# A change to a kernel

A Trainium2 kernel in raw Bass. Each change is traced through the code before it is run; then its result is given, and at the end why.

## The inputs

From the reference program:

~~~python
kernel_name = 'mk_vit_tower_postln_d4_tok_img1024_r4_d58ed1'
~~~

The reference program's inputs, by name, type and shape:

~~~text
x: float32 [32, 3, 96, 96]
L0_tok_W_lin: float32 [256, 768]
L0_tok_b_lin: float32 [256]
L0_tok_class_token: float32 [1, 1, 256]
L0_tok_position_embeddings: float32 [1, 37, 256]
L0_attn_w_attn: float32 [256, 768]
L0_attn_b_attn: float32 [768]
L0_attn_w_proj: float32 [256, 256]
L0_attn_b_proj: float32 [256]
L0_ffn_w1: float32 [1024, 256]
L0_ffn_b1: float32 [1024]
L0_ffn_w2: float32 [256, 1024]
L0_ffn_b2: float32 [256]
L1_attn_Wq: float32 [256, 512]
L1_attn_Wk: float32 [256, 512]
L1_attn_Wv: float32 [256, 512]
L1_attn_Wa: float32 [256, 512]
L1_attn_ba: float32 [512]
L1_attn_Wo: float32 [512, 256]
L1_attn_gamma: float32 [256]
L1_attn_beta: float32 [256]
L1_ffn_w1: float32 [256, 1024]
L1_ffn_b1: float32 [1024]
L1_ffn_w2: float32 [1024, 256]
L1_ffn_b2: float32 [256]
L2_attn_W_qkv: float32 [768, 256]
L2_attn_b_qkv: float32 [768]
L2_attn_W_o: float32 [256, 256]
L2_attn_b_o: float32 [256]
L2_ffn_router_kernel_DE: float32 [256, 8]
L2_ffn_kernel_gating_EDF: float32 [8, 256, 512]
L2_ffn_kernel_up_EDF: float32 [8, 256, 512]
L2_ffn_kernel_down_EFD: float32 [8, 512, 256]
L3_attn_w_down_q: float32 [128, 256]
L3_attn_w_down_kv: float32 [128, 256]
L3_attn_w_up_q: float32 [1024, 128]
L3_attn_w_up_k: float32 [1024, 128]
L3_attn_w_up_v: float32 [1024, 128]
L3_attn_w_out: float32 [256, 1024]
L3_attn_ln_scale: float32 [256]
L3_attn_ln_bias: float32 [256]
L3_ffn_clip_x: float32 [1]
L3_ffn_clip_down: float32 [1]
L3_ffn_w_gate: float32 [704, 256]
L3_ffn_w_up: float32 [704, 256]
L3_ffn_w_down: float32 [256, 704]
~~~

## The kernel

This version passes the check below. Parts that the changes do not touch are left out, as marked.

~~~python
import concourse.bass as bass
from concourse import mybir
from contextlib import ExitStack
F32 = mybir.dt.float32
F32R = mybir.dt.float32r
BF16 = mybir.dt.bfloat16
I32 = mybir.dt.int32
U32 = mybir.dt.uint32
ALU = mybir.AluOpType
ACT = mybir.ActivationFunctionType
AX = mybir.AxisListType
B, T, D = 32, 37, 256
PER = 3
R = PER * T
NT = -(-B // PER)
KD = D // 128
# ... lines 17 to 31 left out
def after(eng, sem, n):
    if not isinstance(n, int) or n > 0:
        eng.wait_ge(sem, n)
# ... lines 35 to 47 left out
class Core:
    def __init__(self, nc, dram):
        self.nc, self.dram = nc, dram
        sb = nc.alloc_sbuf_tensor
# ... lines 52 to 60 left out
        self.psum = nc.alloc_psum_tensor("psum", [128, 8, 512], F32)
        self.loaded = {}
    def bank(self, n):
        return self.psum[:, n, :]
    def weights(self, stage, parts):
        at, views, loads = [0, 0], {}, []
        for name, rows, n, small in parts:
# ... lines 68 to 91 left out
def load_next(sp, loads, sem):
    for dst, src in loads:
        sp.dma_start(dst, src).then_inc(sem, 16)
# ... lines 95 to 100 left out
def cols(ap, n, w):
    return ap.rearrange("p (n w) -> p n w", n=n, w=w)
# ... lines 103 to 105 left out
        mm = core.nc.tensor.matmul(out, left[a], right[b], start=first and n == 0, stop=last and n == len(passes) - 1)
    return mm
def embed(core, weights, tables, mine, next_loads, next_sem):
    nc, X = core.nc, core.X
    nf = 6
    RING = 4
    with ExitStack() as stack:
        st = Stage(core, stack, "embed")
        sb = lambda n, s, d=F32: stack.enter_context(nc.sbuf_tensor(n, s, d))
# ... lines 115 to 122 left out
        with nc.Block() as block:
            @block.sync
            def _(sp):
                for n, c in enumerate(THIRDS):
                    sp.dma_start(wl[:, c], wl_dram[:, c]).then_inc(w_in[n], 16)
                for t in range(NT):
                    after(sp, low, t - RING + 1)
                    sp.dma_start(ring[:, t % RING], core.dram["patches"][t]).then_inc(patches_in[t % RING], 16)
# ... lines 131 to 133 left out
            def _(pool):
# ... lines 135 to 137 left out
                load_next(pool, next_loads, next_sem)
            @block.scalar
            def _(act):
                for t in range(NT):
                    if t == 0:
                        for n, c in enumerate(THIRDS):
                            act.wait_ge(w_in[n], 16)
                            nc.scalar.activation(wp[0][:, c], wl[:, c], ACT.Copy).then_inc(w_high, 1)
                    act.wait_ge(patches_in[t % RING], 16 * (t // RING + 1))
                    after(act, y_ps, t - 1)
                    nc.scalar.activation(xp[0][:, t % 2], ring[:, t % RING], ACT.Copy).then_inc(high, 1)
# ... lines 149 to 183 left out
IMGS = 6
UNITS = [(u, list(range(2 * u, min(2 * u + 2, NT))), list(range(IMGS * u, min(IMGS * u + IMGS, B)))) for u in range(-(-B // IMGS))]
NU = len(UNITS)
NP = B // 2
PR = 64 + T
# ... lines 189 to 191 left out
def v_phases(units, phase=1):
    return len([1 for u, f in V_PHASES if u < units - 1 or (u == units - 1 and f <= phase)])
def pairs_of(units):
    return min(3 * units, NP)
def head_of(cq, e):
    return 8 * (cq % 2) + 2 * (cq // 2) + e
def pair_attention(core, name, w, mine, next_loads, next_sem, scale, prep=None, route=None):
    nc, X = core.nc, core.X
    NC2 = 2 * R
    S0, PTB, OB, M1, M2 = 0, 4, 5, 6, 7
# ... lines 202 to 204 left out
    with ExitStack() as stack:
        st = Stage(core, stack, name)
        sb = lambda n, s, d=F32: stack.enter_context(nc.sbuf_tensor(f"{name}_{n}", s, d))
        xT = sb("xT", [128, 2, KD, NC2])
# ... lines 209 to 222 left out
        (xT_ps, xT_done, q_ps, q_done, k_ps, k_done, v_ps, v_done, s_ps, shifted, exp_done, pt_ps, pt_done, o_ps, o_done,
         oT_ps, oT_done, y_ps, z_done, var_ready, norm_done, xb_done, zeroed, set_up) = st.sems(
# ... lines 225 to 236 left out
        def width(u):
            return len(UNITS[u][2]) * T
        def at(img):
            return (img % IMGS) * T
        with nc.Block() as block:
            @block.sync
            def _(sp):
                load_next(sp, next_loads, next_sem)
                if route:
                    sp.wait_ge(blank_set, 1)
                    sp.dma_start(core.dram["expert_sums"][SUMS:SUMS + B * T, :].rearrange("(p n) d -> p n d", p=2 * T),
                                 blank[:2 * T].unsqueeze(1).broadcast_to([2 * T, B // 2, D])).then_inc(blank_out, 16)
                    for u in range(NU - 1):
                        sp.wait_ge(norm_done, u + 1)
                        for table, sem in (("expert_rows", route.rows_out), ("expert_sums", route.sums_out)):
                            by_row = core.dram[table][2 * u * R:2 * (u + 1) * R, :].rearrange("(t p) d -> p t d", p=R)
                            for rows in (slice(0, 96), slice(96, R)):
                                sp.dma_start(by_row[rows], X[rows, 2 * u:2 * (u + 1), :]).then_inc(sem, 16)
                    sp.wait_ge(blank_out, 16)
# ... lines 256 to 293 left out
            def _(act):
                act.wait_ge(mine[0], mine[1])
                def x_T(u):
                    act.wait_ge(xT_ps, u + 1)
                    after(act, v_ps, v_phases(u - 1))
                    tiles = UNITS[u][1]
                    if len(tiles) == 2:
                        nc.scalar.activation(xT[:, u % 2].rearrange("p c (t r) -> p c t r", t=2),
                                             core.bank(M1)[:, 0:4 * R].rearrange("p (t c r) -> p c t r", t=2, c=KD), ACT.Copy).then_inc(xT_done, 1)
                    else:
                        nc.scalar.activation(xT[:, u % 2, :, 0:2 * T], cols(core.bank(M1)[:, 0:KD * R], KD, R)[:, :, T:R], ACT.Copy).then_inc(xT_done, 1)
# ... lines 305 to 320 left out
                def exps(s):
                    act.wait_ge(shifted, s + 1)
                    nc.scalar.activation(P[:PR, s % 2, :, 0:T], P[:PR, s % 2, :, 0:T], ACT.Exp, scale=scale).then_inc(exp_done, 1)
                def p_T(s, half):
                    act.wait_ge(pt_ps, 2 * s + half + 1)
                    after(act, o_ps, s - 1)
                    nc.scalar.activation(PT[:PR, s % 2, 4 * half:4 * half + 4].rearrange("p n (b q) -> p n b q", b=2),
                                         cols(core.bank(PTB)[:PR, 0:512], 4, 128).rearrange("p n (b q) -> p n b q", b=2)[:, :, :, 0:T], ACT.Copy).then_inc(pt_done, 1)
# ... lines 329 to 337 left out
                for s in range(STEPS):
# ... lines 339 to 353 left out
                    if route and s == NP:
                        for b in range(ROUTED // 2):
                            act.wait_ge(rt_ps, b + 1)
                            bank = core.bank(M1 if b == 3 else S0 + b)
                            nc.scalar.activation(route.XT[:, :, 2 * b * R:2 * (b + 1) * R].rearrange("p c (t r) -> p c t r", t=2),
                                                 bank[:, 0:2 * KD * R].rearrange("p (t c r) -> p c t r", t=2, c=KD), ACT.Copy).then_inc(rt_done, 1)
                    if prep and 12 <= s < 16:
                        i, part = (s - 12) // 2, prep.quarters[s - 12]
                        act.wait_ge(p_scales, 1)
                        nc.scalar.activation(part, part, ACT.Copy, bias=ROUND, scale=prep.inv[:, i:i + 1]).then_inc(p_scaled, 1)
            @block.vector
            def _(dve):
# ... lines 366 to 369 left out
                nc.vector.tensor_copy(mask[:PR], w["pair_mask"].unsqueeze(1).broadcast_to([PR, 4, T])).then_inc(set_up, 1)
                nc.vector.memset(core.bank(OB)[:PR, 0:272], 1.0).then_inc(set_up, 1)
                def shift(s):
                    dve.wait_ge(s_ps, s + 1)
# ... lines 374 to 377 left out
                    nc.vector.tensor_tensor(P[:PR, s % 2].rearrange("p (j h) k -> p j h k", j=4)[:, :, :, 0:T], scores,
                                            peaks.unsqueeze(3).broadcast_to([PR, 4, 4, T]), ALU.subtract).then_inc(shifted, 1)
                def normalise(s):
# ... lines 381 to 386 left out
                    nc.vector.tensor_tensor(O[:PR, s % 2].rearrange("p c (e d) -> p c e d", e=2),
                                            o[:, :, 0:32].rearrange("p c (e d) -> p c e d", e=2),
                                            r.unsqueeze(3).broadcast_to([PR, 8, 2, 16]), ALU.mult).then_inc(o_done, 1)
                def v_out(u, phase):
# ... lines 391 to 394 left out
                    for e in range(2):
                        rows = slice(64 * e, 64 * e + T)
# ... lines 397 to 400 left out
                def residual(u):
# ... lines 402 to 405 left out
                    nc.vector.tensor_tensor(z[:R, p, 0:n], cols(core.bank(M2)[:R, 0:n * D], n, D), xb[:R, p, 0:n], ALU.add).then_inc(z_done, 1)
# ... lines 407 to 415 left out
                for s in range(STEPS):
# ... lines 417 to 429 left out
                    if prep and s == 3:
                        dve.wait_ge(next_sem, 16 * len(next_loads))
# ... lines 432 to 447 left out
            def _(pe):
                pe.wait_ge(mine[0], mine[1])
                def x_T(u):
# ... lines 451 to 455 left out
                    mm.then_inc(xT_ps, 1)
# ... lines 457 to 463 left out
                def q_project(u):
                    pe.wait_ge(xT_done, u + 1)
                    after(pe, v_done, v_phases(u))
                    project(u, core.bank(M2), 0, q_ps)
                def k_project(u):
                    pe.wait_ge(xT_done, u + 1)
# ... lines 470 to 483 left out
                def score(s):
# ... lines 485 to 491 left out
                    for c in range(2):
                        for b in range(2):
                            a = at(2 * s + b)
                            for j in range(4):
                                rows = slice(32 * j, 32 * j + 32)
# ... lines 497 to 499 left out
                    mm.then_inc(s_ps, 1)
                def p_T(s, half):
                    pe.wait_ge(exp_done, s + 1)
# ... lines 503 to 528 left out
                def o_project(u):
                    pe.wait_ge(oT_done, pairs_of(u + 1))
                    pe.wait_ge(q_done, min(u + 3, NU))
# ... lines 532 to 538 left out
                def routed_T():
                    pe.wait_ge(shifted, NP)
                    pe.wait_ge(v_done, v_phases(NU, 0))
# ... lines 542 to 549 left out
                def routed_logits(first, last):
                    pe.wait_ge(rt_done, last // 2)
                    pe.wait_ge(next_sem, 16 * len(next_loads))
# ... lines 553 to 560 left out
                for s in range(STEPS):
# ... lines 562 to 568 left out
                    if 1 <= s <= NP:
                        p_T(s - 1, 0)
                    if u + 1 < NU:
# ... lines 572 to 579 left out
                    if 1 <= s <= NP:
                        p_T(s - 1, 1)
                    if u + 1 < NU and s % 3 == 0:
# ... lines 583 to 585 left out
                    if u + 1 < NU and s % 3 == 2 and images_of(u + 1, 1):
                        v_project(u + 1, 1)
                    if 1 <= s <= NP:
                        values(s - 1)
                    if route and s == NP:
# ... lines 591 to 593 left out
                o_project(NU - 1)
        st.clear()
def latent_attention(core, w, mine, next_loads, next_sem, scale, prep, lead):
    nc, X = core.nc, core.X
    NC2 = 2 * R
    S0, PTB, UB, M1, M2, M3 = 0, 2, 3, 5, 6, 7
    NQK, RING = 8, 12
    FIRST_BANKS = (0, 1, 3, 4)
    with ExitStack() as stack:
        st = Stage(core, stack, "L3")
        sb = lambda n, s, d=F32: stack.enter_context(nc.sbuf_tensor(f"L3_{n}", s, d))
        xin = lead.xin
        xT = sb("xT", [128, 2, KD, NC2])
# ... lines 607 to 613 stand in the diff
        mx, rc = sb("mx", [128, 2, 16]), sb("rc", [128, 2, 16])
        OT = sb("OT", [128, 8, RING * T])
# ... lines 616 to 624 stand in the diff
        wuq, wuk, wuv = w["L3_wuq"], w["L3_wuk"], w["L3_wuv"]
        wo = cols(w["L3_wo"], 8, D)
# ... lines 627 to 632 stand in the diff
            return slice(img % IMGS * T, (img % IMGS + 1) * T)
        TILE_AT = {4: 0, 5: 1, 7: 2, 8: 3, 10: 4, 11: 5, 13: 6, 14: 7, 15: 8, 16: 9}
        def projected(s):
            return sum(at <= s for at in TILE_AT)
        def pairs_for(t):
            return min((PER * t + PER - 1) // 2, NP - 1) + 1
        def turns(s):
            u, k = unit_of(s), s % 3
            return [(u + 1, n) for n in ((0, 1, 2), (3, 4, 5), (6, 7))[k]] if u + 1 < NU else []
# ... lines 642 to 648 stand in the diff
                    n = len(UNITS[u][1])
                    after(pool, xT_ps, u)
                    pool.wait_ge(pvar, u)
                    nc.gpsimd.tensor_tensor(prs[:R, 0:n], pmv[:R, 0:n, 1], core.eps[:R].broadcast_to([R, n]), ALU.add)
                    pool.drain()
                    nc.gpsimd.tensor_tensor(prs[:R, 0:n], prs[:R, 0:n], core.nhalf[:R, 0:n], ALU.pow)
                    pool.drain()
                    for m, t in enumerate(UNITS[u][1]):
                        last = nc.gpsimd.tensor_scalar(xin[:R, m], X[:R, t, :], pmv[:R, m, 0:1], prs[:R, m:m + 1], ALU.subtract, ALU.mult)
                    last.then_inc(x_staged, 1)
                def combine(u, n):
                    i, e = NQK * u + n, slice(0, width(u))
                    pool.wait_ge(turned, i + 1)
                    after(pool, s_ps, pairs_of(u - 1))
                    dst, a, b = (qT if n < 4 else kT)[:, u % 2, n % 4], by_cos[:, i % 2], by_sin[:, i % 2]
                    nc.gpsimd.tensor_tensor(dst[:, 0, e], a[:, 0, e], b[:, 1, e], ALU.subtract)
                    nc.gpsimd.tensor_tensor(dst[:, 1, e], a[:, 1, e], b[:, 0, e], ALU.add).then_inc(rotated, 1)
                def normalise(s):
                    pool.wait_ge(sum_ready, s + 1)
                    nc.gpsimd.tensor_tensor(P[:PR, s % 2, :, 0:T], P[:PR, s % 2, :, 0:T], rc[:PR, s % 2].unsqueeze(2).broadcast_to([PR, 16, T]),
                                            ALU.mult).then_inc(p_ready, 1)
                def norm(u):
                    p, n = u % 2, len(UNITS[u][1])
# ... lines 672 to 676 left out
                    for m, t in enumerate(UNITS[u][1]):
# ... lines 678 to 684 left out
                for s in range(NP + 1):
                    u, k = unit_of(s), s % 3
# ... lines 687 to 689 left out
                    if s < NP:
# ... lines 691 to 693 left out
                    if k == 0 and u + 2 < NU:
# ... lines 695 to 697 left out
                norm(NU - 2)
                norm(NU - 1)
            @block.scalar
            def _(act):
                act.wait_ge(mine[0], mine[1])
# ... lines 703 to 709 stand in the diff
                        dst = xT[:, u % 2, c, 0:width(u)]
                        if n == 2:
                            a, d = src[:, :, c, :], dst.rearrange("p (t r) -> p t r", t=2)
                        else:
                            a, d = src[:, 0, c, T:R], dst
                        last = nc.scalar.activation(d, a, ACT.Identity, bias=w["L3_bias"][:, c:c + 1], scale=w["L3_scale"][:, c:c + 1])
                    last.then_inc(xT_done, 1)
# ... lines 717 to 726 stand in the diff
                    nc.scalar.activation(U[:, half], core.psum[:, UB:UB + 2, 0:8 * T], ACT.Copy).then_inc(u_done, 1)
                def exps(s):
                    act.wait_ge(shifted, s + 1)
                    nc.scalar.activation(P[:PR, s % 2, :, 0:T], P[:PR, s % 2, :, 0:T], ACT.Exp, scale=scale).then_inc(exp_done, 1)
                def p_T(s, half):
                    act.wait_ge(pt_ps, 2 * s + half + 1)
                    after(act, u_ps, 2 * (s - 1))
                    nc.scalar.activation(PT[:PR, s % 2, 4 * half:4 * half + 4].rearrange("p n (b q) -> p n b q", b=2),
                                         cols(core.bank(PTB)[:PR, 0:512], 4, 128).rearrange("p n (b q) -> p n b q", b=2)[:, :, :, 0:T], ACT.Copy).then_inc(pt_done, 1)
                def o_T(s, half):
                    at = 2 * s % RING * T
                    act.wait_ge(o_ps, 2 * s + half + 1)
                    after(act, y_ps, (2 * s + 1 - RING) // PER + 1)
                    nc.scalar.activation(OT[:, 4 * half:4 * half + 4, at:at + 2 * T], cols(core.bank(M3)[:, 0:8 * T], 4, 2 * T), ACT.Copy).then_inc(oT_done, 1)
                x_T(0)
# ... lines 742 to 749 stand in the diff
                        p_T(s - 1, 0)
                    if s < NP:
                        exps(s)
                    if k == 2 and u + 2 < NU:
                        x_T(u + 2)
                    if s >= 1:
                        p_T(s - 1, 1)
                    if k == 2 and u + 2 < NU:
                        c_out(u + 2)
                    if s >= 1:
# ... lines 760 to 767 stand in the diff
                        act.wait_ge(p_scales, 1)
                        for part, i in prep.thirds(s - 8):
                            last = nc.scalar.activation(part, part, ACT.Copy, bias=ROUND, scale=prep.inv[:, i:i + 1])
                        last.then_inc(p_scaled, 1)
            @block.vector
            def _(dve):
                def input_stats(u):
                    after(dve, x_staged, u - 1)
                    for m, t in enumerate(UNITS[u][1]):
                        nc.vector.bn_stats(pstat[:R, m], X[:R, t, :])
                    dve.drain()
                    for m in range(len(UNITS[u][1])):
                        last = nc.vector.bn_aggr(pmv[:R, m], pstat[:R, m])
                    last.then_inc(pvar, 1)
                def turn(u, n):
                    i, k = NQK * u + n, len(UNITS[u][2])
                    bank = core.bank(M1 if u else FIRST_BANKS[n % 4])
                    src = cols(bank[:, 0:2 * NC2], 2, NC2)[:, :, 0:k * T].rearrange("p h (i t) -> p h i t", i=k)
                    dve.wait_ge(qk_ps, i + 1)
                    after(dve, rotated, i - 1)
# ... lines 788 to 790 left out
                    last.then_inc(turned, 1)
                def shift(s):
                    dve.wait_ge(s_ps, s + 1)
                    peaks = mx[:PR, s % 2].rearrange("p (j h) -> p j h", j=2)
# ... lines 795 to 797 left out
                    nc.vector.tensor_tensor(P[:PR, s % 2].rearrange("p (j h) k -> p j h k", j=2)[:, :, :, 0:T], scores,
                                            peaks.unsqueeze(3).broadcast_to([PR, 2, 8, T]), ALU.subtract).then_inc(shifted, 1)
                def sums(s):
                    dve.wait_ge(exp_done, s + 1)
                    after(dve, p_ready, s - 1)
                    nc.vector.tensor_reduce(rc[:PR, s % 2], P[:PR, s % 2, :, 0:T], AX.X, ALU.add)
                    dve.drain()
                    nc.vector.reciprocal(rc[:PR, s % 2], rc[:PR, s % 2]).then_inc(sum_ready, 1)
                def residual(t):
# ... lines 807 to 810 left out
                    nc.vector.scalar_tensor_tensor(z[:R, p, m], X[:R, t, :], 2.0, core.bank(M2)[:R, 0:D], ALU.mult, ALU.add).then_inc(z_done, 1)
# ... lines 812 to 824 left out
                for s in range(NP + 1):
# ... lines 826 to 839 left out
                    if k == 2 and u + 3 < NU:
                        input_stats(u + 3)
                    if s == 5:
                        dve.wait_ge(next_sem, 16 * len(next_loads))
# ... lines 844 to 855 left out
                    if s >= NP - 1:
# ... lines 857 to 866 left out
            def _(pe):
                pe.wait_ge(mine[0], mine[1])
                def x_T(u):
                    after(pe, x_staged, u)
                    after(pe, xT_done, min(u, 1))
                    after(pe, oT_done, 2 * (3 * (u - 2) + 1))
                    for m, t in enumerate(UNITS[u][1]):
                        for c in range(KD):
                            mm = nc.tensor.transpose(core.bank(M3)[:, (m * KD + c) * R:(m * KD + c + 1) * R], xin[:R, m, c * 128:(c + 1) * 128],
                                                     core.ident[:R, :R])
                    mm.then_inc(xT_ps, 1)
# ... lines 878 to 884 stand in the diff
                                                  start=kd == 0, stop=kd == KD - 1)
                    mm.then_inc(c_ps, 1)
                def up(u, n):
                    i, g = NQK * u + n, n % 4
                    pe.wait_ge(c_done, u + 1)
                    after(pe, turned, i if u else i - 3)
                    bank = core.bank(M1 if u else FIRST_BANKS[n % 4])
                    wu = wuq if n < 4 else wuk
                    for h in range(2):
# ... lines 894 to 911 stand in the diff
                    pe.wait_ge(rotated, NQK * (u + 1))
                    after(pe, shifted, s)
                    if rows2:
                        pe.wait_ge(half_ps, s + 1)
                    for g in range(4):
                        for b in range(2):
                            for h in range(2):
                                for j in range(2):
                                    rows = slice(64 * rows2 + 32 * j, 64 * rows2 + 32 * j + 32)
                                    at = (4 * rows2 + g) * T
                                    mm = nc.tensor.matmul(core.bank(S0 + j)[64 * b:64 * b + T, at:at + T],
                                                          qT[rows, u % 2, g, h, own(2 * s + b)], kT[rows, u % 2, g, h, own(2 * s + b)],
                                                          start=h == 0, stop=h == 1)
                    mm.then_inc(s_ps if rows2 else half_ps, 1)
                def p_T(s, half):
                    pe.wait_ge(p_ready, s + 1)
                    after(pe, pt_done, 2 * s + half)
                    for i in range(4):
                        cq = 4 * half + i
                        mm = nc.tensor.transpose(core.bank(PTB)[:PR, 128 * i:128 * i + PR],
                                                 P[:PR, s % 2, 2 * cq:2 * cq + 2].rearrange("p e k -> p (e k)")[:, 0:PR], core.ident[:PR, :PR])
# ... lines 933 to 944 stand in the diff
                    pe.wait_ge(u_done, 2 * s + half + 1)
                    after(pe, oT_done, 2 * s + half)
                    for i in range(4):
                        for e in range(2):
                            head = 2 * (4 * half + i) + e
                            mm = nc.tensor.matmul(core.bank(M3)[64 * e:64 * e + 64, 2 * i * T:2 * (i + 1) * T], wuv[:, 64 * head:64 * (head + 1)],
                                                  U[:, half, e, 2 * i * T:2 * (i + 1) * T], start=True, stop=True)
                    mm.then_inc(o_ps, 1)
# ... lines 953 to 959 stand in the diff
                    first = min(PER * t, B - PER) % RING * T
                    for c in range(8):
                        mm = nc.tensor.matmul(core.bank(M2)[:R, 0:D], OT[:, c, first:first + R], wo[:, c, :], start=c == 0, stop=c == 7)
                    mm.then_inc(y_ps, 1)
                def weights_T(i):
                    s, b, used = prep.ROUNDS[i]
                    pe.wait_ge(p_quantised, 3)
                    if used is None:
                        pe.wait_ge(turned, NQK * NU)
                    elif used < 0:
                        pe.wait_ge(shifted, NP)
                    else:
                        pe.wait_ge(pT_done, used + 1)
                    for dst, src in prep.pieces(i, core.bank(b)):
                        rows = src.shape[0]
                        mm = nc.tensor.transpose(dst, src, core.identb[:rows, :rows])
                    mm.then_inc(pT_ps, 1)
                x_T(0)
                latents(0)
                for n in range(NQK):
                    up(0, n)
# ... lines 981 to 988 stand in the diff
                    u, k = unit_of(s), s % 3
                    todo = turns(s)
                    if s < NP:
                        score(s, 0)
                        score(s, 1)
                    if s == NP:
# ... lines 995 to 1000 left out
                    if k == 2 and u + 2 < NU:
# ... lines 1002 to 1004 left out
                    if s in TILE_AT and k == 1 and s < NP:
# ... lines 1006 to 1009 left out
                    if k == 2 and u + 2 < NU:
# ... lines 1011 to 1013 left out
                    if s in TILE_AT and (k != 1 or s == NP):
# ... lines 1015 to 1017 left out
                    if s >= 1:
                        gather(s - 1, 1)
                    if s == NP:
                        weights_T(3)
                    if s >= 1:
# ... lines 1023 to 1030 stand in the diff
                        up(*late[1])
                    if s == NP - 1:
                        weights_T(0)
                o_project(NT - 1, NP)
        st.clear()
def decay_attention(core, w, mine, next_loads, next_sem):
    nc, X = core.nc, core.X
    nh, hd, DI = 8, 64, 512
    with ExitStack() as stack:
        st = Stage(core, stack, "L1a")
        sb = lambda n, s, d=F32: stack.enter_context(nc.sbuf_tensor(f"L1a_{n}", s, d))
        xin = sb("xin", [128, 2, D])
        xT = [sb("xT_high", [128, 2, KD, R], F32R), sb("xT_low", [128, 2, KD, R], F32R)]
# ... lines 1044 to 1062 left out
        (pvar, x_staged, xT_ps, xT_high, xT_low, q_ps, q_done, k_ps, k_done, n2_ready, rn_ready, v_ps, v_done, a_ps, a_clamped,
         la_high, la_low, e_ps, e_done, qT_ps, qs_done, kT_ps, kT_done, ks_done, s_ps, s_done, oT_ps, oT_done,
         y_ps, z_done, var_ready, rstd_ready, norm_done, set_up, w_high, w_low, mask_turn, rstd_of_first, x_first) = st.sems(
            "pvar x_staged xT_ps xT_high xT_low q_ps q_done k_ps k_done n2_ready rn_ready v_ps v_done a_ps a_clamped "
            "la_high la_low e_ps e_done qT_ps qs_done kT_ps kT_done ks_done s_ps s_done oT_ps oT_done "
            "y_ps z_done var_ready rstd_ready norm_done set_up w_high w_low mask_turn rstd_of_first x_first")
        wo = cols(w["L1_wo"], 4, D)
        with nc.Block() as block:
            @block.sync
            def _(sp):
                load_next(sp, next_loads, next_sem)
            @block.gpsimd
            def _(pool):
# ... lines 1076 to 1079 left out
                def body(i, p):
                    if isinstance(i, int) and i == 0:
                        pool.wait_ge(pvar, 1)
                        rstd_on_pool(core, prs[:R, 0], pmv[:R, 0, 1:2]).then_inc(rstd_of_first, 1)
                    elif live(i, 0):
                        after(pool, xT_ps, i - 1)
                        pool.wait_ge(pvar, i + 1)
# ... lines 1087 to 1094 left out
                        nc.gpsimd.tensor_tensor(xin[:R, p], xin[:R, p], w["L1_beta"], ALU.add).then_inc(x_staged, 1)
# ... lines 1096 to 1106 left out
            def _(act):
                act.wait_ge(mine[0], mine[1])
                for n, c in enumerate("akqv"):
                    nc.scalar.activation(W[0][:, n], cols(w[f"L1_w{c}"], KD, DI), ACT.Copy).then_inc(w_high, 1)
                def body(i, p):
# ... lines 1112 to 1122 left out
                    if F:
                        act.wait_ge(xT_ps, f + 1)
                        after(act, a_ps, f - 1)
                        nc.scalar.activation(xT[0][:, pf], cols(core.bank(5)[:, 0:KD * R], KD, R), ACT.Copy).then_inc(xT_high, 1)
# ... lines 1127 to 1129 left out
                    if O:
                        act.wait_ge(oT_ps, t + 1)
                        after(act, y_ps, t - 1)
                        nc.scalar.activation(OT[:, pt], cols(core.bank(4)[:, 0:4 * R], 4, R), ACT.Copy).then_inc(oT_done, 1)
                    if G:
                        act.wait_ge(kT_ps, g + 1)
                        after(act, ks_done, NBLK * g)
                        nc.scalar.activation(kT[:], cols(core.bank(5)[:, 0:4 * R], 4, R), ACT.Copy).then_inc(kT_done, 1)
                    if F:
# ... lines 1139 to 1141 left out
                        nc.scalar.activation(k[:R, pf], core.bank(7)[:R, :], ACT.Copy).then_inc(k_done, 1)
# ... lines 1143 to 1148 left out
                        nc.scalar.activation(laT[0][:R, pf], la[:R, pf], ACT.Copy).then_inc(la_high, 1)
                        act.wait_ge(q_ps, f + 1)
                        after(act, qT_ps, f - 1)
                        nc.scalar.activation(q[:R, pf], core.bank(6)[:R, :], ACT.Copy).then_inc(q_done, 1)
                tile_loop(act, body, 4)
            @block.vector
            def _(dve):
                def input_stats(i, p):
                    nc.vector.bn_stats(pstat[:R, p], X[:R, i, :])
                    dve.drain()
                    nc.vector.bn_aggr(pmv[:R, p], pstat[:R, p]).then_inc(pvar, 1)
# ... lines 1160 to 1175 left out
                def body(i, p):
# ... lines 1177 to 1185 left out
                    if F:
                        dve.wait_ge(xT_high, f + 1)
                        nc.vector.tensor_tensor(xT[1][:, pf], cols(core.bank(5)[:, 0:KD * R], KD, R), xT[0][:, pf], ALU.subtract).then_inc(xT_low, 1)
# ... lines 1189 to 1218 left out
                    if O:
                        dve.wait_ge(y_ps, t + 1)
                        nc.vector.scalar_tensor_tensor(z[:R, pt], X[:R, t, :], 2.0, core.bank(4)[:R, 0:D],
                                                       ALU.mult, ALU.add).then_inc(z_done, 1)
# ... lines 1223 to 1236 left out
                    if G:
                        dve.wait_ge(s_ps, g + 1)
# ... lines 1239 to 1244 left out
            def _(pe):
# ... lines 1246 to 1251 left out
                def body(i, p):
# ... lines 1253 to 1267 left out
                    if F:
                        if isinstance(f, int) and f == 0:
                            pe.wait_ge(x_first, 1)
                        else:
                            pe.wait_ge(x_staged, f)
# ... lines 1273 to 1276 left out
                        mm.then_inc(xT_ps, 1)
# ... lines 1278 to 1315 left out
                    if G:
# ... lines 1317 to 1326 left out
                        mm.then_inc(s_ps, 1)
# ... lines 1328 to 1336 left out
        self.core = core
# ... lines 1338 to 1372 left out
        mm = core.nc.tensor.matmul(core.bank(LOGITS)[:R, t * 8:(t + 1) * 8], XT[:, c, t * R:(t + 1) * R], router[:, c, :],
                                   start=c == 0, stop=c == KD - 1)
# ... lines 1375 to 1382 left out
        sb = lambda n, s, d=F32: stack.enter_context(core.nc.sbuf_tensor(f"lead_{n}", s, d))
# ... lines 1384 to 1387 left out
        sb = lambda n, s, d=F32: stack.enter_context(nc.sbuf_tensor(f"int8_{n}", s, d))
# ... lines 1389 to 1394 left out
class GluWeights:
    I = 704
    CH = [(c * 128, min(128, 704 - c * 128)) for c in range(-(-704 // 128))]
# ... lines 1398 to 1401 left out
        sb = lambda n, s, d=F32: stack.enter_context(nc.sbuf_tensor(f"glu_{n}", s, d))
# ... lines 1403 to 1414 left out
    def pieces(self, i, bank):
        out = []
        for n, (kind, b) in enumerate(self.GROUPS_OF[i]):
            for u in range(2):
                c = 2 * b + u
                o, rows = self.CH[c]
                for k in range(KD):
                    at = n * 512 + (u * KD + k) * 128
# ... lines 1423 to 1427 left out
    def columns(self, i, bank):
        out = []
        for n, (kind, b) in enumerate(self.GROUPS_OF[i]):
            src = bank.bitcast(BF16)[:, n * 512:(n + 1) * 512]
            if kind == "d":
                for u in range(2):
                    rows = self.CH[2 * b + u][1]
# ... lines 1435 to 1441 left out
    return core.nc.vector.tensor_reduce(out, src, AX.X, ALU.max, apply_absolute_value=True)
# ... lines 1443 to 1446 left out
def pe_transpose_x(core, pe, XT_ps, src, ident, bf, evacuated, ready=None):
    nc = core.nc
    w = R + 1 if bf else R
    for n in range(0, NT, 2):
# ... lines 1451 to 1454 left out
        bank = core.bank(4 + b % 4)
        if bf:
            bank = bank.bitcast(BF16)
        for t in range(n, min(n + 2, NT)):
            for c in range(KD):
                at = ((t - n) * KD + c) * w
                mm = nc.tensor.transpose(bank[:, at:at + R], src(t, c), ident)
        mm.then_inc(XT_ps, 1)
def act_evacuate_x(core, act, XT_ps, XT, bf, evacuated):
    nc = core.nc
    w = R + 1 if bf else R
    for n in range(0, NT, 2):
# ... lines 1467 to 1469 left out
        bank = core.bank(4 + b % 4)
# ... lines 1471 to 1474 left out
        nc.scalar.activation(dst, src, ACT.Copy).then_inc(evacuated, 1)
# ... lines 1476 to 1493 left out
    bank = core.bank(4 + b % 4).bitcast(BF16)
# ... lines 1495 to 1497 left out
    def __init__(self, core, st, sb, groups=GROUPS):
        self.core, self.groups = core, groups
# ... lines 1500 to 1537 left out
def int8_ffn(core, w, mine, next_loads, next_sem, prep):
    nc, X = core.nc, core.X
    nf = 8
    with ExitStack() as stack:
        st = Stage(core, stack, "L0f")
        sb = lambda n, s, d=F32: stack.enter_context(nc.sbuf_tensor(f"L0f_{n}", s, d))
# ... lines 1544 to 1569 left out
        with nc.Block() as block:
            @block.sync
            def _(sp):
                load_next(sp, next_loads, next_sem)
# ... lines 1574 to 1628 left out
            def _(act):
                nc.scalar.activation(warm[:], core.eps[:], ACT.Gelu)
                act.wait_ge(in_scale, 1)
                for t0, k in (GROUPS[0], GROUPS[2]):
                    nc.scalar.activation(XR[:R, t0:t0 + k], X[:R, t0:t0 + k], ACT.Copy, bias=ROUND, scale=inv[:R, 0:1]).then_inc(x_scaled, 1)
                def x_out(b):
                    act.wait_ge(xt_ps, b + 1)
                    src, dst = x_columns(core, XT, b)
                    nc.scalar.activation(dst, src, ACT.Copy).then_inc(xt_done, 1)
# ... lines 1638 to 1647 left out
                for t in range(NT):
                    after(act, hq_done, len([a for a in on_dve if a <= t - 4]))
                    nc.scalar.activation(HR[:, t % 4], H[:, :, t * R:(t + 1) * R], ACT.Copy, bias=ROUND, scale=inv[:, 1:2]).then_inc(h_scaled, 1)
# ... lines 1651 to 1705 left out
def fixed_point_ffn(core, w, mine, next_loads, next_sem):
# ... lines 1707 to 1711 left out
    with ExitStack() as stack:
        st = Stage(core, stack, "L1f")
        sb = lambda n, s, d=F32: stack.enter_context(nc.sbuf_tensor(f"L1f_{n}", s, d))
# ... lines 1715 to 1717 left out
        A = sb("sum", [128, 1, W6])
        N, EX, C, S = sb("rounded", [128, 3, W6]), sb("excess", [128, 4, W6]), sb("clipped", [128, 2, W6]), sb("segment", [128, 2, W6])
# ... lines 1720 to 1742 left out
        with nc.Block() as block:
            @block.sync
            def _(sp):
                load_next(sp, next_loads, next_sem)
# ... lines 1747 to 1751 left out
            def _(act):
                def x_out(b):
# ... lines 1754 to 1756 left out
                    nc.scalar.activation(XT[:, :, 2 * b * R:(2 * b + m) * R].rearrange("p c (t r) -> p t c r", t=m), src, ACT.Copy).then_inc(xt_done, 1)
                def enter(n):
# ... lines 1759 to 1772 left out
                    nc.scalar.activation(part(N, n), part(A, n), ACT.Copy, bias=FINE).then_inc(rounded, 1)
# ... lines 1774 to 1882 left out
            def _(pe):
                def x_T(b):
                    after(pe, xt_done, b - 3)
                    for t in range(2 * b, min(2 * b + 2, NT)):
                        for c in range(KD):
                            at = ((t - 2 * b) * KD + c) * R
# ... lines 1889 to 1932 left out
def experts_ffn(core, w, mine, next_loads, next_sem, route, lead):
    nc, X = core.nc, core.X
    NEX, NF = 8, 512
    WE = 3 * KD * 512
    RING = 6
    rows, sums = core.dram["expert_rows"], core.dram["expert_sums"]
# ... lines 1939 to 1942 left out
    with ExitStack() as stack:
        st = Stage(core, stack, "L2f")
        sb = lambda n, s, d=F32: stack.enter_context(nc.sbuf_tensor(f"L2f_{n}", s, d))
        EW = sb("EW", [128, NEX, WE])
        W1 = sb("W1", [128, WE])
        GATE, UP, DOWN = (slice(n * KD * NF, (n + 1) * KD * NF) for n in range(3))
# ... lines 1949 to 1952 left out
        at = (RING + 2) * D
# ... lines 1954 to 1961 left out
        nothing = sb("nothing", [1, 2 * D], BF16)
# ... lines 1963 to 1976 left out
        both, rank = sb("both", [128, NT, NEX], BF16), sb("rank", [128, NT, NEX])
# ... lines 1978 to 1995 left out
        def by_tile(dram, p, t0, k):
            return dram[t0 * R:(t0 + k) * R, :].rearrange("(t p) d -> p t d", p=R)[p]
        with nc.Block() as block:
# ... lines 1999 to 2302 left out
            def _(pe):
                pe.wait_ge(mine[0], mine[1])
                for b in range(ROUTED // 2, NXB):
                    for t in range(2 * b, min(2 * b + 2, NT)):
                        for c in range(KD):
                            at = ((t - 2 * b) * KD + c) * R
# ... lines 2309 to 2343 left out
                def half(j, bank, part, sem):
                    for c in range(KD):
                        own = EW[:, expert[j], part.start + c * NF:part.start + (c + 1) * NF]
# ... lines 2347 to 2361 left out
                for j in range(NS + 1):
# ... lines 2363 to 2386 left out
                    if j >= 1:
# ... lines 2388 to 2390 left out
                        for c in range(4):
                            own = EW[:, expert[j - 1], DOWN.start + c * D:DOWN.start + (c + 1) * D]
# ... lines 2393 to 2400 left out
def quantised_glu(core, w, mine, out, prep):
    nc, X = core.nc, core.X
    CH, NC_ = prep.CH, prep.NC
    with ExitStack() as stack:
        st = Stage(core, stack, "L3f")
        sb = lambda n, s, d=F32: stack.enter_context(nc.sbuf_tensor(f"L3f_{n}", s, d))
# ... lines 2407 to 2601 left out
def tower(nc, dram, out):
    core = Core(nc, dict(dram, expert_rows=nc.dram_tensor("expert_rows", (B * T, D), F32).ap(),
                         expert_sums=nc.dram_tensor("expert_sums", (2 * SUMS, D), F32).ap()))
# ... lines 2605 to 2642 left out
    def row(a, rows=R):
# ... lines 2644 to 2721 left out
def kernel(**inputs):
# ... lines 2723 to 2727 left out
    dram = {n: nc.dram_tensor(n, a.shape, mybir.dt.from_np(a.dtype), kind="ExternalInput").ap() for n, a in arrays.items()}
# ... lines 2729 to 2732 left out
~~~

## The check

Each version is built for the chip and then run in the instruction-level simulator with its race detector on. The run must end, and the outputs must be finite and agree with the reference within bounds. A version can fail by a data race, a semaphore race, a deadlock, NaN or inf, wrong values, a read of memory that it has not written, or a refusal by the build. The simulator fills memory that was never written with NaN and refuses most reads of bytes that still belong to an earlier tile. The race detector takes semaphore waits and drains, with what follows from them, as order. Queue order serves between TensorE's matmuls and transposes, except in the row-tile case below; on another engine it does not order a compute instruction's write after an earlier compute instruction's read, whatever the distance. It also counts as data races, when nothing orders them, two engines on one PSUM bank and 32-partition quadrant, reads included; two matmuls from different row tiles of one tiling mode into one bank and quadrant; and two Pool instructions in which different Q7 cores both read or both write the same 16 partitions, the cores being counted from each operand's start partition. A wait on an engine's compute instruction covers its earlier compute instructions. Most reads of SBUF or PSUM bytes last written under another tensor's name are refused, padding included.

## Change 1, to the kernel above

~~~diff
--- before.py
+++ after.py
@@ -607,7 +607,7 @@
         cT = sb("cT", [128, 2, 2, NC2])
         by_cos, by_sin = sb("by_cos", [128, 2, 2, NC2]), sb("by_sin", [128, 2, 2, NC2])
         qT, kT = sb("qT", [128, 2, 4, 2, NC2]), sb("kT", [128, 2, 4, 2, NC2])
-        c_nat = sb("c_nat", [128, 6, 2, 128])
+        c_nat, by_tile = sb("c_nat", [128, 2, IMGS, 128]), sb("by_tile", [128, 2, 2, 128])
         U = sb("U", [128, 2, 2, 8 * T])
         P = sb("P", [128, 2, 16, 64])
         PT = sb("PT", [128, 2, 8, 2 * T])
@@ -616,9 +616,9 @@
         z = sb("z", [128, 2, 2, D])
         stat, mv, rs = sb("stat", [128, 2, 2, 6]), sb("mv", [128, 2, 2, 2]), sb("rs", [128, 2, 2])
         pstat, pmv, prs = sb("pstat", [128, 2, 6]), sb("pmv", [128, 2, 2]), sb("prs", [128, 2])
-        (pvar, x_staged, xT_ps, xT_done, c_ps, c_done, qk_ps, turned, rotated, nat_ps, nat_done, half_ps, s_ps, shifted, exp_done, sum_ready, p_ready,
+        (pvar, x_staged, xT_ps, xT_done, c_ps, c_done, qk_ps, turned, rotated, nat_ps, nat_done, even_moved, odd_moved, half_ps, s_ps, shifted, exp_done, sum_ready, p_ready,
          pt_ps, pt_done, u_ps, u_done, o_ps, oT_done, y_ps, z_done, var_ready, norm_done, zeroed, gaps_set) = st.sems(
-            "pvar x_staged xT_ps xT_done c_ps c_done qk_ps turned rotated nat_ps nat_done half_ps s_ps shifted exp_done sum_ready p_ready "
+            "pvar x_staged xT_ps xT_done c_ps c_done qk_ps turned rotated nat_ps nat_done even_moved odd_moved half_ps s_ps shifted exp_done sum_ready p_ready "
             "pt_ps pt_done u_ps u_done o_ps oT_done y_ps z_done var_ready norm_done zeroed gaps_set")
         p_scales, p_scaled, p_quantised, pT_ps, pT_done = st.sems("p_scales p_scaled p_quantised pT_ps pT_done")
         wdq, wdkv = cols(w["L3_wdq"], KD, 128), cols(w["L3_wdkv"], KD, 128)
@@ -627,6 +627,11 @@
         scores = core.psum[:PR, S0:S0 + 2, 0:8 * T].rearrange("p j (h k) -> p j h k", h=8)
         def width(u):
             return len(UNITS[u][2]) * T
+        def rows_of(u):
+            return R if len(UNITS[u][1]) == 2 else width(u)
+        nat_moved = (even_moved, odd_moved)
+        def moves(u):
+            return 16 * sum(2 * min(PER, len(UNITS[v][2])) for v in range(u % 2, u + 1, 2))
         def unit_of(s):
             return s // 3
         def own(img):
@@ -642,7 +647,16 @@
         with nc.Block() as block:
             @block.sync
             def _(sp):
-                load_next(sp, next_loads, next_sem)
+                for u in range(NU):
+                    n = len(UNITS[u][1])
+                    sp.wait_ge(nat_done, u + 1)
+                    after(sp, u_ps, 2 * pairs_of(u - 1))
+                    for i in range(min(PER, len(UNITS[u][2]))):
+                        for e in range(2):
+                            sp.dma_start(c_nat[64 * e:64 * e + T, u % 2].rearrange("p (m i) c -> p m i c", m=2)[:, 0:n, i],
+                                         by_tile[i * T:(i + 1) * T, u % 2, 0:n]).then_inc(nat_moved[u % 2], 16)
+                    if u == 0:
+                        load_next(sp, next_loads, next_sem)
             @block.gpsimd
             def _(pool):
                 def stage(u):
@@ -703,7 +717,7 @@
                 def x_T(u):
                     act.wait_ge(xT_ps, u + 1)
                     after(act, c_ps, u - 1)
-                    after(act, nat_ps, pairs_of(u - 1))
+                    after(act, nat_ps, u - 1)
                     n = len(UNITS[u][1])
                     src = core.bank(M3)[:, 0:n * KD * R].rearrange("p (t c r) -> p t c r", t=n, c=KD)
                     for c in range(KD):
@@ -717,10 +731,12 @@
                 def c_out(u):
                     act.wait_ge(c_ps, u + 1)
                     nc.scalar.activation(cT[:, u % 2, :, 0:width(u)], cols(core.bank(M2)[:, 0:2 * NC2], 2, NC2)[:, :, 0:width(u)], ACT.Copy).then_inc(c_done, 1)
-                def nat_out(s):
-                    act.wait_ge(nat_ps, s + 1)
-                    after(act, u_ps, 2 * (s - 5))
-                    nc.scalar.activation(c_nat[:PR, s % 6], cols(core.bank(M2)[:PR, 0:256], 2, 128), ACT.Copy).then_inc(nat_done, 1)
+                def nat_out(u):
+                    n, rows = len(UNITS[u][1]), rows_of(u)
+                    act.wait_ge(nat_ps, u + 1)
+                    after(act, nat_moved[u % 2], moves(u - 2) if u >= 2 else 0)
+                    nc.scalar.activation(by_tile[:rows, u % 2, 0:n], cols(core.bank(M2)[:rows, 256 * (u % 2):256 * (u % 2) + 128 * n], n, 128),
+                                         ACT.Copy).then_inc(nat_done, 1)
                 def u_out(s, half):
                     act.wait_ge(u_ps, 2 * s + half + 1)
                     after(act, o_ps, 2 * s + half - 1)
@@ -742,8 +758,8 @@
                 c_out(0)
                 x_T(1)
                 c_out(1)
-                for p in range(3):
-                    nat_out(p)
+                nat_out(0)
+                nat_out(1)
                 for s in range(NP + 1):
                     u, k = unit_of(s), s % 3
                     if s >= 1:
@@ -760,8 +776,8 @@
                         u_out(s - 1, 0)
                         u_out(s - 1, 1)
                         o_T(s - 1, 0)
-                    if s + 3 < NP:
-                        nat_out(s + 3)
+                    if k == 2 and u + 2 < NU:
+                        nat_out(u + 2)
                     if s >= 1:
                         o_T(s - 1, 1)
                     if 8 <= s < 14:
@@ -878,7 +894,8 @@
                 def latents(u):
                     pe.wait_ge(xT_done, u + 1)
                     after(pe, c_done, min(u, 1))
-                    after(pe, nat_done, 3 * u - 1 if u > 1 else 0)
+                    after(pe, nat_done, u if u > 1 else 0)
+                    after(pe, z_done, projected(3 * u - 5) if u > 1 else 0)
                     for n, wd in ((0, wdq), (1, wdkv)):
                         for kd in range(KD):
                             mm = nc.tensor.matmul(core.bank(M2)[:, n * NC2:n * NC2 + width(u)], wd[:, kd, :], xT[:, u % 2, kd, 0:width(u)],
@@ -894,18 +911,15 @@
                         mm = nc.tensor.matmul(bank[:, h * NC2:h * NC2 + width(u)], wu[:, (2 * g + h) * 128:(2 * g + h + 1) * 128],
                                               cT[:, u % 2, n // 4, 0:width(u)], start=True, stop=True)
                     mm.then_inc(qk_ps, 1)
-                def naturals(s):
-                    u, k = unit_of(s), s % 3
+                def naturals(u):
+                    rows, at = rows_of(u), 256 * (u % 2)
                     pe.wait_ge(c_done, max(u + 1, 2))
-                    after(pe, nat_done, s)
-                    if k == 2 and u + 1 < NU:
-                        pe.wait_ge(c_done, u + 2)
-                    after(pe, z_done, projected(s - 3))
-                    for b in range(2):
+                    after(pe, nat_done, u if u < 2 else 0)
+                    after(pe, z_done, projected(3 * u - 4) if u > 1 else 0)
+                    for m in range(len(UNITS[u][1])):
                         for kd in range(KD):
-                            for e in range(2):
-                                mm = nc.tensor.matmul(core.bank(M2)[64 * e:64 * e + T, b * 128:(b + 1) * 128], xT[:, u % 2, kd, own(2 * s + b)], wdkv[:, kd, :],
-                                                      start=kd == 0, stop=kd == KD - 1)
+                            mm = nc.tensor.matmul(core.bank(M2)[:rows, at + m * 128:at + (m + 1) * 128], xT[:, u % 2, kd, m * R:m * R + rows], wdkv[:, kd, :],
+                                                  start=kd == 0, stop=kd == KD - 1)
                     mm.then_inc(nat_ps, 1)
                 def score(s, rows2):
                     u = unit_of(s)
@@ -933,12 +947,12 @@
                     mm.then_inc(pt_ps, 1)
                 def gather(s, half):
                     pe.wait_ge(pt_done, 2 * s + half + 1)
-                    pe.wait_ge(nat_done, s + 1)
+                    pe.wait_ge(nat_moved[unit_of(s) % 2], moves(unit_of(s)))
                     after(pe, u_done, 2 * s + half)
                     for b in range(2):
                         for e in range(2):
                             rows = slice(64 * e, 64 * e + T)
-                            mm = nc.tensor.matmul(cols(core.bank(UB + e)[:, 0:8 * T], 4, 2 * T)[:, :, b * T:(b + 1) * T], c_nat[rows, s % 6, b, :],
+                            mm = nc.tensor.matmul(cols(core.bank(UB + e)[:, 0:8 * T], 4, 2 * T)[:, :, b * T:(b + 1) * T], c_nat[rows, unit_of(s) % 2, (2 * s + b) % IMGS, :],
                                                   PT[rows, s % 2, 4 * half:4 * half + 4, b * T:(b + 1) * T], start=True, stop=True)
                     mm.then_inc(u_ps, 1)
                 def values(s, half):
@@ -953,7 +967,7 @@
                 def o_project(t, s):
                     u, k = unit_of(s), s % 3
                     pe.wait_ge(oT_done, 2 * pairs_for(t))
-                    pe.wait_ge(nat_done, min(s + 3, NP))
+                    pe.wait_ge(nat_done, min((s + 3) // 3 + 1, NU))
                     if k == 2 and u + 2 < NU:
                         pe.wait_ge(c_done, u + 3)
                     after(pe, z_done, t)
@@ -981,8 +995,9 @@
                     if n == 3:
                         x_T(1)
                         latents(1)
-                for p in range(3):
-                    naturals(p)
+                    if n == 5:
+                        naturals(0)
+                naturals(1)
                 pe.wait_ge(zeroed, 1)
                 pe.wait_ge(gaps_set, 1)
                 for s in range(NP + 1):
@@ -1023,8 +1038,8 @@
                         values(s - 1, 0)
                     if s == NP:
                         weights_T(4)
-                    if s + 3 < NP:
-                        naturals(s + 3)
+                    if k == 2 and u + 2 < NU:
+                        naturals(u + 2)
                     if s >= 1:
                         values(s - 1, 1)
                     if len(late) > 1:
~~~

### Trace

1. The hunks in order.
 - `c_nat` becomes [128, 2, IMGS, 128], and a new `by_tile` [128, 2, 2, 128] appears.
 - Two semaphores, `even_moved` and `odd_moved`, are added.
 - `rows_of`, `nat_moved` and `moves` are added.
 - The SP queue gains a loop of SBUF-to-SBUF DMAs; `load_next` moves inside it, after unit 0.
 - ACT `x_T` waits on `nat_ps` in units; `nat_out` works per unit from bank M2 into `by_tile`.
 - The ACT prologue and step loop call `nat_out` per unit.
 - PE `latents` and `naturals` get new waits; `naturals` writes 111 rows per tile at column 256*(u%2).
 - `gather` waits on `nat_moved` and reads `c_nat` by unit and image.
 - `o_project` counts `nat_done` in units.
 - The PE prologue and loop call `naturals` per unit.

2. Constants. NT=11, NP=16, NU=6. Units 0 to 4 have two tiles and six images; unit 5 has tile 10 and images 30 and 31. Tile 10 begins at image 29 (`min(PER * t, B - PER)`), which is why ACT `x_T` copies only `T:R` for it, into columns 0:74. `rows_of(5)` is therefore 74, matching.

3. `naturals` shapes. For u=0, m=1: the stationary is `xT[:, 0, kd, 111:222]`, [128,111]; the moving is [128,128]; the output is M2[:111, 128:256]. For u=1 the outputs end at column 512, exactly the bank. For u=5: stationary 0:74, output M2[:74, 256:384]. Each m group runs kd=0 with start then kd=1, one group after the other. Could a start clear an open group? The Trainium skill's PSUM page says start clears bits, not data, over the bank; each earlier group is already complete, so its values stand.

4. Do the rows reach the right images? `by_tile` rows i*37:(i+1)*37 of tile m hold local image 3m+i. The destination `rearrange("p (m i) c -> p m i c", m=2)[:, 0:n, i]` is image 3m+i, shape [37, n, 128], as the source. `gather` reads `(2 * s + b) % IMGS`: s=4 gives images 8 and 9, slots 2 and 3 of unit 1; s=15 gives slots 0 and 1 of unit 5, filled by i=0,1 with n=1. Both halves e=0,1 are written at partitions 64e to 64e+37, the same rows `gather` takes. The rows between are not read there.

5. Counts. Each full unit issues 3*2 DMAs, 96. `moves` gives 96, 192, 288 for u=0,2,4 and 96, 192, 256 for u=1,3,5; unit 5 issues 2*2 DMAs, 64. Can another unit's increments help meet one of these waits? Unit u's DMAs need `nat_done` u+1, and `nat_out(u)` first waits `moves(u-2)`, so units of one parity never overlap in flight. The wait is for the full sum, which the DMA page requires. Each gather of unit u precedes unit u+2's increments, because SP waits `u_ps` for them.

6. Buffer reuse. `c_nat` slot u%2: SP waits `2 * pairs_of(u - 1)`, for u=2 that is 6, namely gathers 0 to 2, exactly unit 0. For u=5 it is 24, through unit 3. For u=0 and 1 the argument is not positive. `by_tile` slot: the `moves(u-2)` wait covers both the old DMAs' reads and the ACT overwrite. The DMA's read is ordered behind the ACT write by `nat_done`. These close.

7. `xT` slot: ACT `x_T(u)` overwrites what `latents(u-2)` and `naturals(u-2)` read; `c_ps` u-1 and `nat_ps` u-1 cover both. For u=2 this needs `nat_ps` 1, produced in the PE prologue.

8. Bank M2 is shared by latents, naturals, o_project, ACT and DVE. Prologue: `latents(1)` waits `c_done` 1. `naturals(0)` waits `c_done` 2, so `c_out(1)` has read. `naturals(1)` waits `nat_done` 1. `latents(2)` waits `nat_done` 2. Different columns do not excuse one bank, but each turn has a wait.

9. Loop, step s=3u-4 (2, 5, 8, 11). `latents(u)` waits `nat_done` u and `z_done` of `projected(3u-5)`. For u=3: `nat_done` 3 and z 1, the o_project of step 4. The o_project at step 5 comes after the latents slot (`k != 1`), and waits `c_done` u+3 in its own unit numbering, thus 4: `c_out(3)`. `naturals(3)` then waits `c_done` 4 and `z_done` `projected(5)`=2, so the DVE read is over. It has no `nat_done` wait, but `latents(3)` ahead of it had one.
 The exact calls at old lines 1002 to 1017 are left out; the printed conditions and waits fit this order.

10. `o_project` elsewhere: `(s+3)//3+1` is s//3+2. At s=4 that is 3, and naturals 0,1,2 were issued by step 2. At s=13 it is 6, and `naturals(5)` was issued at step 11. At s=16 it is capped at 6. It is neither too few nor ahead of what has been issued. Steps with k=0 or 1 need no `c_done`, since the preceding naturals waited for it.

11. Deadlock? In the prologue PE's `naturals(0)` needs `c_out(1)`, whose `x_T(1)` and `latents(1)` precede it at n==3; ACT order is x_T, c_out, x_T, c_out, nat_out twice, consistent. At step 2 ACT runs `o_T(s-1,0)`, then `nat_out(2)`, then `o_T(s-1,1)`; PE runs values half 0, naturals, values half 1. These match. `naturals` at step s waits for `projected(s)` residuals, the bound the removed `projected(s - 3)` expression set for the naturals issued in that step, so DVE gains no earlier demand.
 SP: u=2 needs `nat_done` 3 (step 2) and gather 2 (step 3); its data is first needed by gather 6 in step 7. u=5 needs gather 11 (step 12); gather 15 is in step 16. `nat_out(4)` at step 8 needs `moves(2)`, ready after step 3. `load_next` follows unit 0's moves and the printed DVE wait on `next_sem` is at s=5. No cycle.

12. End of stage. Are the new semaphores at rest before `st.clear()`? PE waits 288 on even and 256 on odd, the final values.

13. Legality and space. SBUF-to-SBUF DMA on SP needs no cast; ACT reads PSUM and writes SBUF. `c_nat` stays 6144 bytes per partition; `by_tile` adds 2048. The total is not formable from the printed lines, and the growth is small. The operand of `gather` still starts at partition 0 or 64.

14. Weighing. No fault remains among the printed lines. The riskiest new access is the DMA into `c_nat` while PE gathers; it closes by `after(sp, u_ps, 2 * pairs_of(u - 1))` and by gather's `moves(unit_of(s))`. Residual risk lies in the SBUF total and the left-out PE and DVE lines. The forecast is a pass.

Verdict before the run: it passes the check (chance of passing: 86 in 100).

### Result

The version passed the check. It also gave the right result on a Trainium2 chip.

## Why change 1 passed

A near version failed with a data race:

~~~text
PsumBankConflict: PSUM bank conflict (core 0): Activation READ(psum) and the earlier PE WRITE(psum) both use PSUM bank 6, partitions 0-31, and nothing orders them: the earlier instruction is PE instruction #4061 and engine Activation is only synchronized with PE instructions through #4057.
Prior Instruction I-12560 :  PE Matmult out=[dt.float32@psum_set+3456:[[4096, 111], [1, 128]]] in=[dt.float32@weights_odd_set+384:[[6400, 128], [1, 128]], dt.float32@L3_xT_set+777:[[888, 128], [1, 111]]] start_tensor_calc=False stop_tensor_calc=True tile_size=(128, 128) tile_position=(0, 0)  update:S[L3_nat_ps]++1
[cut]
~~~

From that version to this one (the hunks that bear on the fault; 6 others are left out):

~~~diff
--- before.py
+++ after.py
@@ -914,4 +915,5 @@
                     rows, at = rows_of(u), 256 * (u % 2)
                     pe.wait_ge(c_done, max(u + 1, 2))
+                    after(pe, nat_done, u if u < 2 else 0)
                     after(pe, z_done, projected(3 * u - 4) if u > 1 else 0)
                     for m in range(len(UNITS[u][1])):
~~~

The easiest place to break was bank M2 (`M1, M2, M3 = 5, 6, 7`, so bank 6) in the PE prologue. `naturals(0)` writes its columns 0:256 and `naturals(1)` its columns 256:512, while ACT's `nat_out(0)` reads the first half. Disjoint columns give no safety: the check counts two engines on one bank and quadrant, and the Trainium skill's PSUM page says a different address in the same bank and quadrant still collides.

In this version `after(pe, nat_done, u if u < 2 else 0)` makes `naturals(1)` wait for `nat_done` 1, the increment of `nat_out(0)`. For u of 2 or more, `latents(u)` already waits `nat_done` u.

The near version lacks that line. Its message names a PE write at `psum_set+3456`: 3456 - 6*512 = 384, and `L3_xT_set+777` is 444 + 222 + 111. So it is an odd unit's m=1, kd=1, the matmul that raises `nat_ps`. `naturals(3)` has the same addresses, but in the printed code `latents(3)` waits `nat_done` 3 ahead of it, so `naturals(1)` is the one left open. ACT is synchronized through #4057, four PE instructions before #4061, and `naturals(1)` has four matmuls. So #4057 is likely the end of `naturals(0)`, whose `nat_ps` 1 lets `nat_out(0)` start, if the near version called the two back to back; its prologue is not printed, and in this version `up(0, 6)` and `up(0, 7)` stand between them. The ACT read is likely that one, as the message does not print its access pattern.

The trace in hindsight. The forecast was right. Step 8 decided it: it quoted the wait of `naturals(1)` on `nat_done` 1 and refused disjoint columns as an excuse, which is the near version's exact fault. Step 14 named the `c_nat` DMA as the riskiest access instead, though step 8 had closed the real one.

The recounts hold: `moves` 96, 192, 288 and 96, 192, 256; `u_ps` waits 6 and 24; `c_nat` at 6144 bytes.

Step 9 rested partly on left-out calls, and step 13 could not form the space total. The pass settles both for this version: it built, and no race was reported.

To carry over. When several small products are packed into column halves of one PSUM bank, and another engine may read the earlier half before the new matmul group is written, check that this group waits for that read, in the prologue as well as in the loop.
